# A change to a kernel

A Trainium2 kernel in raw Bass. Each change is traced through the code before it is run; then its result is given, and at the end why.

## The inputs

From the reference program:

~~~python
kernel_name = 'mk_flamingo_gated_d1_seqx_r2_8cf811'
~~~

The reference program's inputs, by name, type and shape:

~~~text
x: float32 [2, 2048, 512]
ctx_1024: float32 [2, 77, 512]
mask_BxS_ff1: float32 [2, 2048]
mask_BxS2_ik0: int32 [2, 77]
g_xattn: float32 [1]
g_ffn: float32 [1]
L0_xattn_Ws: float32 [512, 512]
L0_xattn_W: float32 [512, 512]
L0_xattn_w: float32 [512, 1]
L0_xattn_b: float32 [1, 512]
L0_xattn_Wcw: float32 [1, 512]
L0_xattn_bcw: float32 [1]
L0_xattn_Wcb: float32 [1, 512]
L0_xattn_bcb: float32 [1]
L0_ffn_clip_x: float32 [1]
L0_ffn_clip_down: float32 [1]
L0_ffn_w_gate: float32 [1408, 512]
L0_ffn_w_up: float32 [1408, 512]
L0_ffn_w_down: float32 [512, 1408]
~~~

## The kernel

This version passes the check below. Parts that the changes do not touch are left out, as marked.

~~~python
import concourse.bass as bass
from concourse import mybir
from contextlib import ExitStack
def flamingo_gated_block(nc, x, ctx_in, q_mask, g_xattn, g_ffn, Ws, W, w, b, Wcw, bcw, Wcb, bcb,
                         clip_x, clip_down, w_gate, w_up, w_down, out, h_spill):
    f32 = mybir.dt.float32
    bf16 = mybir.dt.bfloat16
    i32 = mybir.dt.int32
    ALU = mybir.AluOpType
    ACT = mybir.ActivationFunctionType
    AX = mybir.AxisListType.X
    B, S, D = x.shape
    T = ctx_in.shape[1]
    I = w_gate.shape[0]
    P = 128
    TILES = B * S // P
    EC = D // P
    IC = I // P
    RB = B * S // 512
    QB = S // 512
    BTL = 4
    SLOTS = 6
    SPILLED = RB - SLOTS
    C4 = 4
    TG = -(-T // C4)
    UNITS = 2 * (TG - 1) + 1
    BODIES = (TG - 1) // 2
    DIRECT = 14
    SUMMED = UNITS - 2
    NEG = -1e30
    PAD = -3e38
    EPS = 1e-5
    QMAX = 127.0
    MAGIC = 12582912.0
    x_rows = x.rearrange("b s d -> (b s) d")
    out_rows = out.rearrange("b s d -> (b s) d")
    x_tiles = x_rows.rearrange("(t p) d -> p t d", p=P)
    stack = ExitStack()
    with stack:
        def sb(name, shape, dt=f32):
            return stack.enter_context(nc.sbuf_tensor(name, shape, dt))
        def sem(name):
            return stack.enter_context(nc.semaphore(name))
        big = sb("big", [P, SLOTS * IC * 512])
        XF = TILES * D
        xf = big[:, 0:XF].rearrange("p (t c) -> p t c", t=TILES)
        TH = 4 * C4 * 2 * 512
        th = big[:, XF:XF + TH].rearrange("p (s j e f) -> p s j e f", s=4, j=C4, e=2)
        th_last = big[:, XF + 2 * TH // 4:XF + 2 * TH // 4 + EC * 512].rearrange("p (e f) -> p e f", e=EC)
        rho_sb = big[:, XF + TH:XF + TH + 512]
# ... lines 51 to 60 left out
        wcb_bc = early[:, 1024:1024 + 2 * EC * P].rearrange("p (c k m) -> p c k m", c=2, k=EC)
        wd = sb("wd", [P, IC, D], bf16)
        aux = sb("aux", [P, 7680])
        w_sb = aux[:, 0:2048].rearrange("p (k e) -> p k e", k=EC)
        xn = aux[:, 2048:3072].rearrange("p (s c) -> p s c", s=2)
        xnT = aux[:, 3072:4096].rearrange("p (s k c) -> p s k c", s=2, k=EC)
        wstage = aux[:, 4096:4096 + I]
        wq_sb = aux[:, 5504:5504 + I // 2].bitcast(bf16)
        e_sb = aux[:, 6272:6272 + 4 * C4 * TG].rearrange("p (t j g) -> p t j g", t=BTL, j=C4)
        prod = aux[:, 6656:6656 + 4 * C4 * TG].rearrange("p (t j g) -> p t j g", t=BTL, j=C4)
        sd_bc = aux[:, 4096:4608].rearrange("p (k c) -> p k c", k=EC)
        xqT = aux[:, 0:2048].bitcast(bf16).rearrange("p (s k r) -> p s k r", s=2, k=EC)
        xt = aux[:, 2048:3584].rearrange("p (s c) -> p s c", s=3)
        xu = aux[:, 3584:4608].rearrange("p (s c) -> p s c", s=2)
        sg = aux[:, 4608:5632].rearrange("p (s c) -> p s c", s=2)
        xq = aux[:, 5632:6144].bitcast(bf16).rearrange("p (s c) -> p s c", s=2)
        y = aux[:, 6144:7168].rearrange("p (s c) -> p s c", s=2)
        scol = aux[:, 7168:7680]
        ident = sb("ident", [P, P])
        identb = sb("identb", [P, P], bf16)
        bcast = sb("bcast", [P, P])
        atxt = sb("atxt", [P, EC, B * T])
        crow = sb("crow", [P, 2, B, C4, TG])
        wslide = sb("wslide", [P, EC, 63])
        wst = sb("wst", [P, 2, EC, 32])
# ... lines 86 to 93 left out
        negm = sb("negm", [P, B])
        bn = sb("bn", [P, TILES, 6])
        mean = sb("mean", [P, TILES])
        var = sb("var", [P, TILES])
        rstd = sb("rstd", [P, TILES])
        ta = sb("ta", [P, TILES])
        tb = sb("tb", [P, TILES])
        mxn = sb("mxn", [P, TILES])
        mstd = sb("mstd", [P, TILES])
        smx = sb("smx", [P, BTL])
        den = sb("den", [P, TILES])
        num = sb("num", [P, 2, TILES])
        gate_ws = sb("gate_ws", [P, 2, TILES])
        resA = sb("resA", [P, TILES])
        resB = sb("resB", [P, TILES])
        alpha = sb("alpha", [P, TILES])
        beta = sb("beta", [P, TILES])
        gmax = sb("gmax", [P, 4])
        wsc = sb("wsc", [P, 4])
        sgu = sb("sgu", [P, IC, 2])
        sgux = sb("sgux", [P, IC, 2])
        sd = sb("sd", [P, EC])
        hm = sb("hm", [P, RB * IC])
        ps = stack.enter_context(nc.psum_tensor("ps", [P, 8 * 512], f32))
        def bank(k):
            return ps[:, k * 512:(k + 1) * 512]
        def bankb(k):
            return bank(k).bitcast(bf16)
        SCORE, SOFTB, TB, PB, WB = 0, 1, (2, 3), (4, 5), (6, 7)
        FIRST = (4, 5, 6, 7)
        y_ready = sem("y_ready")
        out_stored = [sem(f"out_stored{k}") for k in range(2)]
        x_in = [sem(f"x_in{k}") for k in range(TILES // 4)]
        w_in = sem("w_in")
        text_in = sem("text_in")
# ... lines 129 to 150 left out
        tile_projected = sem("tile_projected")
        xnT_ready = sem("xnT_ready")
# ... lines 153 to 168 left out
        dve_chain = sem("dve_chain")
        stats_ready = sem("stats_ready")
        xn_ready = sem("xn_ready")
        wc_spread = sem("wc_spread")
        txt_transposed = sem("txt_transposed")
        txt_copied = sem("txt_copied")
        txt_projected = sem("txt_projected")
        atxt_ready = sem("atxt_ready")
        crow_projected = sem("crow_projected")
        crow_ready = sem("crow_ready")
        rho_copied = sem("rho_copied")
        rho_transposed = sem("rho_transposed")
        smx_ready = sem("smx_ready")
        soft_step = sem("soft_step")
        den_ready = sem("den_ready")
        wt_step = sem("wt_step")
        wq_transposed = sem("wq_transposed")
        wq_copied = sem("wq_copied")
        mstd_step = sem("mstd_step")
        sd_spread = sem("sd_spread")
        max_spread = sem("max_spread")
        max_transposed = sem("max_transposed")
        sd_transposed = sem("sd_transposed")
        scol_ready = sem("scol_ready")
# ... lines 193 to 197 left out
        NC = len(cuts)
        GU_BLOCKS, D_BLOCKS = QB + 1, EC // 2
        assert B == 2 and 2 * GU_BLOCKS + 1 == IC and GU_BLOCKS + D_BLOCKS + 1 == RB
        GU_DMAS = 2 * 16
        D_DMAS = 16
        def blocks(eng, part):
            part(0, 0, 0, "gu", 0, 0)
            with eng.Fori(1, QB) as q:
                part(q, 0, 0, "gu", 2 * q, 2 * q)
            part(QB, 1, 0, "gu", 2 * QB, 2 * QB)
            with eng.Fori(GU_BLOCKS, RB - 1) as q:
                part(q, 1, 1, "d", 2 * q, 2 * q - 2 * GU_BLOCKS)
            part(RB - 1, 1, 1, "last", IC + EC - 1, IC - 1)
        def store_out(sp, n):
            rb, j = order2[n // 4], n % 4
            sp.wait_ge(y_ready, n + 1)
            sp.dma_start(out_rows[(4 * rb + j) * P:(4 * rb + j + 1) * P, :], y[:, n % 2, :])\
              .then_inc(out_stored[n % 2], 16)
        @block.sync
        def _(sp):
            def x_block(g):
                sp.dma_start(xf[:, 4 * g:4 * g + 4, :], x_tiles[:, 4 * g:4 * g + 4, :]).then_inc(x_in[g], 16)
# ... lines 220 to 225 left out
            sp.dma_start(ws_sb, Ws.rearrange("(k p) e -> p k e", p=P)).then_inc(text_in, 16)
            sp.dma_start(w_sb, W.rearrange("(k p) e -> p k e", p=P)).then_inc(w_in, 16)
            for g in range(1, RB):
                x_block(g)
            def weight_in(kind, row, job):
                if not (isinstance(job, int) and job == 0):
                    sp.wait_ge(wq_ready, job)
                if kind == "d":
                    sp.dma_start(wstage[:, :], w_down[bass.ds(row * P, P), :]).then_inc(wt_in, 16)
                else:
                    sp.dma_start(wstage[:, 0:D], w_gate[bass.ds(row * P, P), :]).then_inc(wt_in, 16)
                    sp.dma_start(wstage[:, D:2 * D], w_up[bass.ds(row * P, P), :]).then_inc(wt_in, 16)
            weight_in("gu", 0, 0)
            with sp.Fori(1, 2 * GU_BLOCKS) as k:
# ... lines 240 to 253 left out
            for n in range(TILES):
                q, j = n // 4, n % 4
                rb = order2[q]
                m = TILES + n
                sp.wait_ge(x1_ready, n - 2) if n >= 3 else sp.wait_ge(xu_ready, TILES - 2 + n)
                sp.dma_start(xt[:, m % 3, :], x_rows[(4 * rb + j) * P:(4 * rb + j + 1) * P, :])\
                  .then_inc(xt_in[m % 3], 16)
# ... lines 261 to 271 left out
            for s in range(2):
                sp.wait_ge(out_stored[s], 16 * (TILES // 2))
        @block.gpsimd
        def _(pool):
# ... lines 276 to 282 left out
            nc.gpsimd.memset(zeros[:, :], 0.0).then_inc(consts_ready, 1)
            nc.gpsimd.memset(crow[:, :, :, :, :], 0.0).then_inc(consts_ready, 1)
            for c, src in enumerate((g_xattn, g_ffn, clip_x, clip_down, bcw, bcb)):
                pool.dma_start(scal[:, c:c + 1], src.partition_broadcast(P)).then_inc(scal_in, 16)
# ... lines 287 to 290 left out
            pool.wait_ge(cols_ready, 1)
            nc.gpsimd.tensor_copy(wslide[:, :, 31:32], wcol.unsqueeze(2)).then_inc(consts_ready, 1)
            pool.wait_ge(consts_ready, 4)
            def stationaries(q, g, slot, first=False):
                if not first:
                    pool.wait_ge(scored, UNITS * q + 2 * g - 1)
                nc.gpsimd.tensor_copy(wst[:, slot, :, :], wslide[:, :, bass.ds(g * (-1) + 31, 32)]).then_inc(wst_ready, 1)
            def part(q, bt, prev_bt, kind, job, row):
                start = 0
                if isinstance(q, int) and q == 0:
                    stationaries(0, 0, 0, True)
                    stationaries(0, 1, 1, True)
                    start = 1
                with pool.Fori(start, TG // 2) as i:
                    for s in range(2):
                        stationaries(q, 2 * i + s, s)
# ... lines 307 to 313 left out
        def _(act):
            for i in range(BTL):
                act.wait_ge(xn_transposed, i + 1)
                nc.scalar.activation(xnT0[:, :, i * P:(i + 1) * P], bank(TB[i % 2]).rearrange("p (k c) -> p k c", k=EC),
                                     ACT.Identity).then_inc(xnT_ready, 1)
            for e in range(EC):
                act.wait_ge(tile_projected, e + 1)
                nc.scalar.activation(xf[:, 0:BTL, e * P:(e + 1) * P],
                                     bank(FIRST[e]).rearrange("p (t c) -> p t c", t=BTL), ACT.Identity)\
                  .then_inc(feat_ready, 1)
            def tanh_unit(n, slot):
                act.wait_ge(sums_ready, n + 1)
                nc.scalar.activation(th[:, slot, :, :, :], th[:, slot, :, :, :], ACT.Tanh).then_inc(tanh_done, 1)
            def part(q, bt, prev_bt, kind, job, row):
                for u in range(4):
                    tanh_unit(SUMMED * q + u, u)
# ... lines 330 to 336 left out
                def direct_unit(h):
                    n = DIRECT + 16 * h
                    act.wait_ge(scored, UNITS * q + n - 3)
                    for j in range(C4):
                        for e in range(2):
                            ch = 2 * (DIRECT % 2) + e
                            last = nc.scalar.activation(
                                th[:, DIRECT % 4, j, e, :].rearrange("p (t c) -> p t c", t=BTL),
                                xf[:, bass.ds(BTL * q, BTL), ch * P:(ch + 1) * P], ACT.Tanh,
                                bias=atxt[:, ch, bass.ds(32 * h + (4 * (DIRECT // 2) + bt * T + j), 1)])
                    last.then_inc(tanh_done, 1)
# ... lines 348 to 365 left out
            def scale_x(n):
                act.wait_ge(xt_in[n % 3], 16 * (n // 3 + 1))
                if n >= 2:
                    act.wait_ge(xq_ready, n - 1)
                nc.scalar.activation(xu[:, n % 2, :], xt[:, n % 3, :], ACT.Identity, bias=beta[:, n:n + 1],
                                     scale=alpha[:, n:n + 1]).then_inc(xu_ready, 1)
            def copy_xqT(n):
                rb, j = n // 4, n % 4
                act.wait_ge(xq_transposed, n + 1)
                if rb >= 2 and j == 0:
                    act.wait_ge(up_done, IC * (rb - 1))
                nc.scalar.activation(xqT[:, rb % 2, :, j * P:(j + 1) * P],
                                     bankb(6 + n % 2)[:, 0:D].rearrange("p (k c) -> p k c", k=EC),
                                     ACT.Identity).then_inc(xqT_ready, 1)
# ... lines 380 to 397 left out
            def scale_h(q, c):
                if q >= SLOTS and c == 0:
                    act.wait_ge(h_loaded[q - SLOTS], 16 * NC)
                part = h_slots[:, slot2[q], cuts[c][0]:cuts[c][1], :]
                nc.scalar.activation(part, part, ACT.Copy, scale=gmax[:, 3:4], bias=MAGIC).then_inc(hu_ready, 1)
            def residual(n):
                m = TILES + n
                rb, j = order2[n // 4], n % 4
                g = 4 * rb + j
                act.wait_ge(xt_in[m % 3], 16 * (m // 3 + 1))
                if n >= 2:
                    act.wait_ge(y_ready, n - 1)
                nc.scalar.activation(xu[:, n % 2, :], xt[:, m % 3, :], ACT.Identity, bias=resB[:, g:g + 1],
                                     scale=resA[:, g:g + 1]).then_inc(x1_ready, 1)
# ... lines 412 to 419 left out
        def _(dve):
            steps = [0]
            def link(ins):
                steps[0] += 1
                ins.then_inc(dve_step, 1)
                dve.wait_ge(dve_step, steps[0])
            v = nc.vector
            def move(dst, src):
                return v.tensor_scalar(dst, src, 1.0, None, ALU.mult)
            def chained(lead, ops):
                for k, op in enumerate(ops):
                    if k:
                        dve.wait_ge(dve_chain, lead + k)
                    ins = op()
                    ins.then_inc(dve_chain, 1)
            def rsqrt_ops(o, a, tmp):
                ops = [lambda: v.tensor_scalar(tmp.bitcast(i32), a.bitcast(i32), 1, None, ALU.logical_shift_right),
                       lambda: v.tensor_scalar(o.bitcast(i32), tmp.bitcast(i32), -1.0, float(0x5f3759df),
                                               ALU.mult, ALU.add)]
                for _ in range(3):
                    ops += [lambda: v.tensor_tensor(tmp, o, o, ALU.mult),
                            lambda: v.scalar_tensor_tensor(tmp, tmp, -0.5, a, ALU.mult, ALU.mult),
                            lambda: v.scalar_tensor_tensor(o, tmp, 1.5, o, ALU.add, ALU.mult)]
                return ops
            def mean_rstd_ops(s):
                st, mn, vr, rs, a, c = bn[:, s, :], mean[:, s], var[:, s], rstd[:, s], ta[:, s], tb[:, s]
                return [lambda: v.tensor_tensor(mn, st[:, :, 1], st[:, :, 4], ALU.add),
                        lambda: v.tensor_scalar(mn, mn, 0.5, None, ALU.mult),
                        lambda: v.tensor_tensor(a, st[:, :, 1], st[:, :, 4], ALU.subtract),
                        lambda: v.scalar_tensor_tensor(a, a, 0.25, a, ALU.mult, ALU.mult),
                        lambda: v.tensor_tensor(c, st[:, :, 2], st[:, :, 5], ALU.add),
                        lambda: v.scalar_tensor_tensor(vr, c, 1.0 / D, a, ALU.mult, ALU.add),
                        lambda: v.tensor_scalar(c, vr, EPS, None, ALU.add)] + rsqrt_ops(rs, c, a)
            SHARED = tuple(u for u in range(4) if u != DIRECT % 4)
            STAT = 7 + 2 + 3 * 3
            def row_stats(t):
                v.bn_stats(bn[:, bass.ds(t, 1), :].squeeze(1), xf[:, bass.ds(t, 1), :].squeeze(1)).then_inc(stats_ready, 1)
            def block_stats(q, n, turn, read=True):
                if read:
                    for t in range(BTL * q, BTL * (q + n)):
                        row_stats(t)
                dve.wait_ge(stats_ready, BTL * (q + n))
                chained(STAT * turn, mean_rstd_ops(slice(BTL * q, BTL * (q + n))))
            v.memset(negm[:, :], PAD)
            def normalise(i, s, turn):
                dve.wait_ge(dve_chain, STAT * turn + STAT)
                v.tensor_scalar(xn[:, s, :], xf[:, bass.ds(i, 1), :].squeeze(1), mean[:, bass.ds(i, 1)],
                                rstd[:, bass.ds(i, 1)], ALU.subtract, ALU.mult).then_inc(xn_ready, 1)
                dve.wait_ge(xn_ready, i + 1)
                v.tensor_reduce(mxn[:, bass.ds(i, 1)], xn[:, s, :], AX, ALU.max, apply_absolute_value=True)
            dve.wait_ge(cols_transposed, 1)
            v.tensor_copy(cols16[:, :, :], bank(SOFTB)[:, 0:4 * EC].rearrange("p (c k) -> p c k", c=4)).then_inc(cols_ready, 1)
            dve.wait_ge(x_in[0], 16)
            block_stats(0, 1, 0)
            normalise(0, 0, 0)
            normalise(1, 1, 0)
            dve.wait_ge(cols_ready, 1)
            v.tensor_copy(wcb_bc, cwcol.unsqueeze(3).to_broadcast([P, 2, EC, P])).then_inc(wc_spread, 1)
            dve.wait_ge(txt_transposed, 1)
            v.tensor_copy(txtT[:, 0:2, :], bank(0)[:, 0:2 * B * T].rearrange("p (k n) -> p k n", k=2))
            v.tensor_copy(txtT[:, 2:4, :], bank(1)[:, 0:2 * B * T].rearrange("p (k n) -> p k n", k=2))\
             .then_inc(txt_copied, 1)
            for i in range(2, BTL):
                dve.wait_ge(xn_transposed, i - 1)
                normalise(i, i % 2, 0)
            def text_bias(half):
                dve.wait_ge(txt_projected, half + 1)
                for e in range(2 * half, 2 * half + 2):
                    v.tensor_scalar(atxt[:, e, :], bank(half)[:, (e % 2) * B * T:(e % 2 + 1) * B * T],
                                    bcol[:, e:e + 1], None, ALU.add).then_inc(atxt_ready, 1)
            text_bias(0)
            def sum_unit(q, bt, n, g, half, slot, back):
                wait = n - back
                if not isinstance(wait, int) or wait > 0:
                    dve.wait_ge(scored, wait)
                for j in range(C4):
                    for e in range(2):
                        ch = 2 * half + e
                        last = v.tensor_scalar(th[:, slot, j, e, :].rearrange("p (t c) -> p t c", t=BTL),
                                               xf[:, bass.ds(BTL * q, BTL), ch * P:(ch + 1) * P],
                                               atxt[:, ch, bass.ds(4 * g + bt * T + j, 1)], None, ALU.add)
                last.then_inc(sums_ready, 1)
            def soft_rho(q, bt):
                dve.wait_ge(scored, UNITS * q + UNITS)
                v.tensor_scalar(rho_sb, bank(SCORE), negm[:, bt:bt + 1], None, ALU.add)\
                 .then_inc(rho_copied, 1)
            def view(t):
                return t.rearrange("p (t j g) -> p t j g", t=BTL, j=C4)[:, :, :, 0:TG]
            def soft_shift(q):
                dve.wait_ge(rho_transposed, q + 1)
                v.tensor_reduce(smx[:, :], view(bank(SOFTB)), mybir.AxisListType.XY, ALU.max).then_inc(smx_ready, 1)
                dve.wait_ge(smx_ready, q + 1)
                v.tensor_tensor(e_sb, view(bank(SOFTB)), smx[:, :].unsqueeze(2).unsqueeze(3).to_broadcast([P, BTL, C4, TG]),
                                ALU.subtract).then_inc(shifted, 1)
            def soft_sums(q, bt):
                dve.wait_ge(exp_done, q + 1)
                cols = bass.ds(BTL * q, BTL)
                e3 = e_sb.rearrange("p t j g -> p t (j g)")
                p3 = prod.rearrange("p t j g -> p t (j g)")
                for c in range(2):
                    cr = crow[:, c, bt, :, :].rearrange("p j g -> p (j g)").unsqueeze(1).to_broadcast([P, BTL, C4 * TG])
                    if c == 1:
                        dve.wait_ge(soft_step, 4 * q + 2)
                    v.tensor_tensor(p3, e3, cr, ALU.mult).then_inc(soft_step, 1)
                    dve.wait_ge(soft_step, 4 * q + 1 + 2 * c)
                    v.tensor_reduce(num[:, c, cols], p3, AX, ALU.add).then_inc(soft_step, 1)
                v.tensor_reduce(den[:, cols], e3, AX, ALU.add).then_inc(den_ready, 1)
            def quantise_weights(kind, job):
                parts, width = (1, I) if kind == "d" else (2, 2 * D)
                lead = 4 * job
                step = width // parts
                whole = wstage[:, 0:width]
                before = 2 * GU_BLOCKS
                if kind == "d":
                    dve.wait_ge(wt_in, D_DMAS * job + (GU_DMAS * before - D_DMAS * before + D_DMAS))
                elif kind == "last":
                    dve.wait_ge(wt_in, GU_DMAS * (before + 1) + D_DMAS * EC)
                else:
                    dve.wait_ge(wt_in, GU_DMAS * job + GU_DMAS)
                def scaled():
                    for c in range(parts):
                        part = wstage[:, c * step:(c + 1) * step]
                        last = v.tensor_scalar(part, part, wsc[:, 2 + c:3 + c], MAGIC, ALU.mult, ALU.add)
                    return last
                for k, op in enumerate((
                        lambda: v.tensor_reduce(wsc[:, 0:parts], whole.rearrange("p (c d) -> p c d", c=parts), AX,
                                                ALU.max, apply_absolute_value=True),
                        lambda: v.tensor_scalar(wsc[:, 0:parts], wsc[:, 0:parts], 1.0 / QMAX, None, ALU.mult),
                        lambda: v.reciprocal(wsc[:, 2:2 + parts], wsc[:, 0:parts]),
                        scaled)):
                    if k:
                        dve.wait_ge(wt_step, lead + k)
                    op().then_inc(wt_step, 1)
                dve.wait_ge(wt_step, lead + 4)
                v.tensor_scalar(wq_sb[:, 0:width], whole, MAGIC, QMAX, ALU.subtract, ALU.min).then_inc(wq_ready, 1)
            def keep_scales(kind, row):
                if kind == "d":
                    move(sd[:, bass.ds(row, 1)], wsc[:, 0:1])
                else:
                    move(sgu[:, bass.ds(row, 1), :].squeeze(1), wsc[:, 0:2])
            def copy_weights(kind, job, row):
                dve.wait_ge(wq_transposed, job + 1)
                if kind == "d":
                    move(wd[:, 0:8, bass.ds(row * P, P)], bankb(WB[0]).rearrange("p (j c) -> p j c", j=8))
                    move(wd[:, 8:IC, bass.ds(row * P, P)], bankb(WB[1])[:, 0:(IC - 8) * P]
                         .rearrange("p (j c) -> p j c", j=IC - 8)).then_inc(wq_copied, 1)
                else:
                    move(wgu8[:, :, bass.ds(row * P, P)], bankb(WB[0]).rearrange("p (j c) -> p j c", j=2 * EC))\
                        .then_inc(wq_copied, 1)
            def copy_xnT(i, s):
                dve.wait_ge(xn_transposed, i + 1)
                v.tensor_copy(xnT[:, s, :, :], bank(TB[s]).rearrange("p (k c) -> p k c", k=EC)).then_inc(xnT_ready, 1)
            def copy_feat(i, s):
                dve.wait_ge(tile_projected, i + 1)
                move(xf[:, bass.ds(i, 1), :], bank(PB[s]).unsqueeze(1)).then_inc(feat_ready, 1)
            def fill(q, bt, i, u):
                g = 2 * i + u // 2
                sum_unit(q, bt, UNITS * q + 4 * i + u, g, u % 2, u, 2 if isinstance(i, int) and i == 0 and u < 3 else 3)
            def body(q, bt, i, units=range(4)):
                for u in units:
                    fill(q, bt, i, u)
            def dve_part(q, bt, prev_bt, kind, job, row):
                last_block = kind == "last"
                wkind = kind
                first_block = isinstance(q, int) and q == 0
                if first_block:
                    dve.wait_ge(feat_ready, 2)
                    dve.wait_ge(atxt_ready, 2)
                    fill(0, 0, 0, 0)
                    text_bias(1)
                    dve.wait_ge(feat_ready, EC)
                    dve.wait_ge(atxt_ready, EC)
                    fill(0, 0, 0, 1)
                else:
                    fill(q, bt, 0, 0)
                    fill(q, bt, 0, 1)
# ... lines 596 to 600 left out
                if first_block:
                    dve.wait_ge(mask_in, 16 * C4)
                    for j in range(C4):
                        n = (T - j + C4 - 1) // C4
# ... lines 605 to 613 left out
                    dve.wait_ge(x_in[1], 16)
                    block_stats(1, 1, 1)
                if last_block:
                    soft_sums(q - 1, prev_bt)
                    body(q, bt, 1)
                    quantise_weights("last", job)
                    keep_scales("gu", row)
                    body(q, bt, 2)
                    v.tensor_scalar(mstd[:, :], var[:, :], EPS, None, ALU.add).then_inc(mstd_step, 1)
                    dve.wait_ge(mstd_step, 1)
                    v.tensor_tensor(mstd[:, :], mstd[:, :], rstd[:, :], ALU.mult).then_inc(mstd_step, 1)
                    dve.wait_ge(mstd_step, 2)
                    v.tensor_tensor(mstd[:, :], mstd[:, :], mxn[:, :], ALU.mult)
                    dve.wait_ge(gates_ready, 1)
                    v.tensor_scalar(sig[:, :], sig[:, :], 1.0, None, ALU.add).then_inc(mstd_step, 1)
                    dve.wait_ge(mstd_step, 3)
                    v.reciprocal(sig[:, :], sig[:, :])
                    body(q, bt, 3, SHARED)
                    copy_weights("gu", job, row)
                    v.tensor_copy(sd_bc, sd[:, :].unsqueeze(2).to_broadcast([P, EC, P])).then_inc(sd_spread, 1)
                    for i in range(4, BODIES):
                        body(q, bt, i, SHARED if i == 7 else range(4))
                else:
                    if first_block:
                        for g in range(2, RB):
                            dve.wait_ge(x_in[g], 16)
                    with dve.Fori(0, 2) as h:
                        per = BTL * (RB - 2) // 8
                        def more_stats(k):
                            if first_block:
                                for t in range(per):
                                    row_stats(h * (4 * per) + (2 * BTL + per * k + t))
                        tile = BTL * (q + 1) + 2 * h
                        turn = 1 if first_block else 2
                        normalise(tile, 0, turn)
                        body(q, bt, 4 * h + 1)
                        more_stats(0)
                        copy_xnT(tile, 0)
                        fill(q, bt, 4 * h + 2, 0)
                        fill(q, bt, 4 * h + 2, 1)
                        normalise(tile + 1, 1, turn)
                        fill(q, bt, 4 * h + 2, 2)
                        fill(q, bt, 4 * h + 2, 3)
                        more_stats(1)
                        copy_feat(tile, 0)
                        copy_xnT(tile + 1, 1)
                        fill(q, bt, 4 * h + 3, 0)
                        fill(q, bt, 4 * h + 3, 1)
                        quantise_weights(wkind, job + h)
                        keep_scales(wkind, row + h)
                        fill(q, bt, 4 * h + 3, 3)
                        more_stats(2)
                        copy_feat(tile + 1, 1)
                        fill(q, bt, 4 * h + 4, 0)
                        fill(q, bt, 4 * h + 4, 1)
                        more_stats(3)
                        copy_weights(wkind, job + h, row + h)
                        fill(q, bt, 4 * h + 4, 2)
                        fill(q, bt, 4 * h + 4, 3)
                for u in range(2):
                    sum_unit(q, bt, UNITS * q + 4 * BODIES + u, 2 * BODIES, u, u, 3)
                dve.wait_ge(scored, UNITS * q + UNITS - 4)
                for e in range(EC):
                    last = v.tensor_scalar(th_last[:, e, :].rearrange("p (t c) -> p t c", t=BTL),
                                           xf[:, bass.ds(BTL * q, BTL), e * P:(e + 1) * P],
                                           atxt[:, e, bt * T + T - 1:bt * T + T], None, ALU.add)
                last.then_inc(sums_ready, 1)
                if first_block:
                    block_stats(2, RB - 2, 2, read=False)
                elif not last_block:
                    soft_sums(q - 1, prev_bt)
            blocks(dve, dve_part)
            soft_rho(RB - 1, B - 1)
            soft_shift(RB - 1)
            soft_sums(RB - 1, B - 1)
            dve.wait_ge(den_ready, RB)
            dve.wait_ge(soft_step, 4 * RB)
            link(v.reciprocal(den[:, :], den[:, :]))
            v.tensor_tensor(num[:, :, :], num[:, :, :], den[:, :].unsqueeze(1).to_broadcast([P, 2, TILES]), ALU.mult)\
             .then_inc(soft_done, 1)
            dve.wait_ge(ws_ready, 1)
            link(v.tensor_tensor(ta[:, :], gate_ws[:, 0, :], rstd[:, :], ALU.mult))
            link(v.tensor_scalar(resA[:, :], ta[:, :], tg[:, 0:1], 1.0, ALU.mult, ALU.add))
            link(v.tensor_tensor(resB[:, :], resA[:, :], resA[:, :], ALU.mult))
            link(v.tensor_tensor(resB[:, :], resB[:, :], var[:, :], ALU.mult))
            link(v.tensor_scalar(resB[:, :], resB[:, :], EPS, None, ALU.add))
            for op in rsqrt_ops(alpha[:, :], resB[:, :], tb[:, :]):
                link(op())
            link(v.tensor_tensor(alpha[:, :], alpha[:, :], resA[:, :], ALU.mult))
            link(v.tensor_tensor(tb[:, :], mstd[:, :], alpha[:, :], ALU.mult))
            def scale_of(src, c, turn):
                link(v.tensor_reduce(gmax[:, 0:1], src, AX, ALU.max, apply_absolute_value=True))
                v.tensor_copy(bcast[:, :], gmax[:, 0:1].to_broadcast([P, P])).then_inc(max_spread, 1)
                dve.wait_ge(max_transposed, turn)
                link(v.tensor_reduce(gmax[:, 1:2], bank(6)[:, 0:P], AX, ALU.max))
                link(v.tensor_scalar(gmax[:, 2:3], gmax[:, 1:2], sig[:, c:c + 1], 1.0 / QMAX, ALU.mult, ALU.mult))
                link(v.reciprocal(gmax[:, 3:4], gmax[:, 2:3]))
# ... lines 711 to 714 left out
            def quantise_x(n):
                dve.wait_ge(xu_ready, n + 1)
                link(v.tensor_scalar(xu[:, n % 2, :], xu[:, n % 2, :], MAGIC, MAGIC + QMAX, ALU.add, ALU.min))
                if n >= 2:
                    dve.wait_ge(xq_transposed, n - 1)
                v.tensor_scalar(xq[:, n % 2, :], xu[:, n % 2, :], MAGIC - QMAX - 1.0, MAGIC, ALU.max, ALU.subtract)\
                 .then_inc(xq_ready, 1)
# ... lines 722 to 747 left out
            def quantise_h(q, c):
                c0, c1 = cuts[c]
                part = h_slots[:, slot2[q], c0:c1, :]
                dve.wait_ge(hu_ready, NC * q + c + 1)
                link(v.tensor_scalar(part, part, MAGIC + QMAX, MAGIC - QMAX - 1.0, ALU.min, ALU.max))
                if q >= 2:
                    dve.wait_ge(down_done, 4 * (q - 1))
                v.tensor_scalar(hq[:, q % 2, c0:c1, :], part, MAGIC, None, ALU.subtract).then_inc(hq_ready, 1)
# ... lines 756 to 766 left out
        @block.tensor
        def _(pe):
            mm = nc.tensor.matmul
            def transpose_rows(i, s):
                pe.wait_ge(xn_ready, i + 1)
                for k in range(EC):
                    last = nc.tensor.transpose(bank(TB[s])[:, k * P:(k + 1) * P], xn[:, s, k * P:(k + 1) * P],
                                               ident[:, :])
                last.then_inc(xn_transposed, 1)
            def project_rows(i, s):
                pe.wait_ge(xnT_ready, i + 1)
                if not (isinstance(i, int) and i < 2):
                    pe.wait_ge(feat_ready, i - 1)
                for e in range(EC):
                    for k in range(EC):
                        last = mm(bank(PB[s])[:, e * P:(e + 1) * P], w_sb[:, k, e * P:(e + 1) * P],
                                  xnT[:, s, k, :], start=(k == 0), stop=(k == EC - 1))
                last.then_inc(tile_projected, 1)
            pe.wait_ge(consts_ready, 1)
            pe.wait_ge(cols_in, 64)
            nc.tensor.transpose(bank(SOFTB)[:, 0:4 * EC], rows16[:, :], ident[0:4 * EC, 0:4 * EC]).then_inc(cols_transposed, 1)
            transpose_rows(0, 0)
            transpose_rows(1, 1)
            pe.wait_ge(text_in, 32)
            pe.wait_ge(cols_ready, 1)
            for k in range(EC):
                for bt in range(B):
# ... lines 794 to 796 left out
            last.then_inc(txt_transposed, 1)
            for i in range(2, BTL):
                pe.wait_ge(xnT_ready, i - 1)
                transpose_rows(i, i % 2)
            def project_text(half):
                for e in range(2 * half, 2 * half + 2):
                    for k in range(EC):
                        last = mm(bank(half)[:, (e % 2) * B * T:(e % 2 + 1) * B * T],
                                  ws_sb[:, k, e * P:(e + 1) * P], txtT[:, k, :], start=(k == 0), stop=(k == EC - 1))
                last.then_inc(txt_projected, 1)
            def project_first(e):
                for k in range(EC):
                    last = mm(bank(FIRST[e]), w_sb[:, k, e * P:(e + 1) * P], xnT0[:, k, :], start=(k == 0),
                              stop=(k == EC - 1))
                last.then_inc(tile_projected, 1)
            pe.wait_ge(txt_copied, 1)
            project_text(0)
            pe.wait_ge(w_in, 16)
            pe.wait_ge(xnT_ready, BTL)
            project_first(0)
            project_first(1)
# ... lines 818 to 828 left out
            def open_scores(q):
                if not (isinstance(q, int) and q == 0):
                    pe.wait_ge(rho_copied, q)
                for j in range(C4):
                    mm(bank(SCORE)[32 * j:32 * j + 32, :], zeros[:, :], w_sb[:, 0, :], start=True, stop=True,
                       skip_group_check=True)
            def score_unit(n, grp, half, slot, wslot):
                if half == 0:
                    pe.wait_ge(wst_ready, grp + 1)
                pe.wait_ge(tanh_done, n + 1)
                for e in range(2):
                    for j in range(C4):
                        last = mm(bank(SCORE)[32 * j:32 * j + 32, :], wst[:, wslot, 2 * half + e, :],
                                  th[:, slot, j, e, :], start=False, stop=True, skip_group_check=True)
                last.then_inc(scored, 1)
            def score_last(n, grp, wslot):
                pe.wait_ge(wst_ready, grp + 1)
                pe.wait_ge(tanh_done, n + 1)
                for e in range(EC):
                    last = mm(bank(SCORE)[0:32, :], wst[:, wslot, e, :], th_last[:, e, :], start=False, stop=True,
                              skip_group_check=True)
                last.then_inc(scored, 1)
            def transpose_scores(q):
                pe.wait_ge(rho_copied, q + 1)
                for t in range(BTL):
                    last = nc.tensor.transpose(bank(SOFTB)[:, t * P:(t + 1) * P], rho_sb[:, t * P:(t + 1) * P],
                                               ident[:, :])
                last.then_inc(rho_transposed, 1)
            def transpose_weights(kind, job):
                pe.wait_ge(wq_ready, job + 1)
                if kind == "d":
                    chunks = [(c // 8, (c % 8) * P, c * P) for c in range(IC)]
                else:
                    chunks = [(0, (2 * k + g) * P, g * D + k * P) for k in range(EC) for g in range(2)]
                for bk, col, src in chunks:
                    last = nc.tensor.transpose(bankb(WB[bk])[:, col:col + P], wq_sb[:, src:src + P], identb[:, :])
                last.then_inc(wq_transposed, 1)
            def body(q, i, units=range(4)):
                for u in units:
                    score_unit(UNITS * q + 4 * i + u, TG * q + 2 * i + u // 2, u % 2, u, u // 2)
            def part(q, bt, prev_bt, kind, job, row):
                last_block = kind == "last"
                wkind = kind
                open_scores(q)
                if not (isinstance(q, int) and q == 0):
                    transpose_scores(q - 1)
                body(q, 0)
                if last_block:
                    body(q, 1)
                    body(q, 2)
                    transpose_weights("gu", job)
                    with pe.Fori(3, BODIES) as i:
                        body(q, i)
                else:
                    with pe.Fori(0, 2) as h:
                        tile = BTL * (q + 1) + 2 * h
                        transpose_rows(tile, 0)
                        body(q, 4 * h + 1)
                        project_rows(tile, 0)
                        body(q, 4 * h + 2, (0, 1))
                        transpose_rows(tile + 1, 1)
                        body(q, 4 * h + 2, (2, 3))
                        body(q, 4 * h + 3, (0, 1))
                        project_rows(tile + 1, 1)
                        body(q, 4 * h + 3, (2, 3))
                        transpose_weights(wkind, job + h)
                        body(q, 4 * h + 4)
                for u in range(2):
                    score_unit(UNITS * q + 4 * BODIES + u, TG * q + 2 * BODIES, u, u, 0)
                score_last(UNITS * q + UNITS - 1, TG * q + TG - 1, 1)
            blocks(pe, part)
            transpose_scores(RB - 1)
            pe.wait_ge(sd_spread, 1)
            for j in range(EC):
                last = nc.tensor.transpose(bank(TB[0])[:, j * P:(j + 1) * P], sd_bc[:, j, :], ident[:, :])
            last.then_inc(sd_transposed, 1)
            pe.wait_ge(max_spread, 1)
            nc.tensor.transpose(bank(6)[:, 0:P], bcast[:, :], ident[:, :]).then_inc(max_transposed, 1)
            def transpose_xq(n):
                pe.wait_ge(xq_ready, n + 1)
                if n >= 2:
                    pe.wait_ge(xqT_ready, n - 1)
                for k in range(EC):
                    last = nc.tensor.transpose(bankb(6 + n % 2)[:, k * P:(k + 1) * P],
                                               xq[:, n % 2, k * P:(k + 1) * P], identb[:, :])
                last.then_inc(xq_transposed, 1)
# ... lines 915 to 919 left out
            for rb in range(RB):
                pe.wait_ge(xqT_ready, 4 * (rb + 1))
                for i in range(IC):
                    m = rb * IC + i
                    for g in range(2):
                        if m >= 3:
                            pe.wait_ge(silu_done if g == 0 else h_ready, m - 2)
                        for k in range(EC):
                            last = mm(bank(3 * g + m % 3), wgu8[:, 2 * k + g, i * P:(i + 1) * P],
                                      xqT[:, rb % 2, k, :], start=(k == 0), stop=(k == EC - 1))
                        last.then_inc(up_done if g else gate_done, 1)
                    if rb + 1 < RB and i in (2, 4, 6, 8):
                        transpose_xq(4 * (rb + 1) + i // 2 - 1)
# ... lines 933 to 947 left out
_INS = ['x', 'ctx_1024', 'mask_BxS2_ik0', 'g_xattn', 'g_ffn', 'L0_xattn_Ws', 'L0_xattn_W', 'L0_xattn_w',
        'L0_xattn_b', 'L0_xattn_Wcw', 'L0_xattn_bcw', 'L0_xattn_Wcb', 'L0_xattn_bcb', 'L0_ffn_clip_x',
        'L0_ffn_clip_down', 'L0_ffn_w_gate', 'L0_ffn_w_up', 'L0_ffn_w_down']
def kernel(**inputs):
# ... lines 952 to 957 left out
    for name in _INS:
        a = _np.ascontiguousarray(inputs[name])
        arrays[f"in_{name}_dram"] = a
        args.append(nc.dram_tensor(f"in_{name}_dram", a.shape, _mybir.dt.from_np(a.dtype), kind="ExternalInput").ap())
    shape = arrays["in_x_dram"].shape
    out = nc.dram_tensor("out_0_dram", shape, _mybir.dt.float32, kind="ExternalOutput").ap()
    ffn = arrays["in_L0_ffn_w_gate_dram"].shape[0]
    spill = nc.dram_tensor("hidden_spill", (2, 128, ffn // 128, 512), _mybir.dt.float32, kind="Internal").ap()
# ... lines 966 to 969 left out
~~~

## The check

Each version is built for the chip and then run in the instruction-level simulator with its race detector on. The run must end, and the outputs must be finite and agree with the reference within bounds. A version can fail by a data race, a semaphore race, a deadlock, NaN or inf, wrong values, a read of memory that it has not written, or a refusal by the build. The simulator fills memory that was never written with NaN and refuses most reads of bytes that still belong to an earlier tile.

## Change 1, to the kernel above

~~~diff
--- before.py
+++ after.py
@@ -25,7 +25,7 @@
     TG = -(-T // C4)
     UNITS = 2 * (TG - 1) + 1
     BODIES = (TG - 1) // 2
-    DIRECT = 14
+    DIRECT = 12
     SUMMED = UNITS - 2
     NEG = -1e30
     PAD = -3e38
@@ -67,7 +67,7 @@
         wstage = aux[:, 4096:4096 + I]
         wq_sb = aux[:, 5504:5504 + I // 2].bitcast(bf16)
         e_sb = aux[:, 6272:6272 + 4 * C4 * TG].rearrange("p (t j g) -> p t j g", t=BTL, j=C4)
-        prod = aux[:, 6656:6656 + 4 * C4 * TG].rearrange("p (t j g) -> p t j g", t=BTL, j=C4)
+        prod = aux[:, 6656:6656 + 2 * 4 * C4 * TG].rearrange("p (c t n) -> p c t n", c=2, t=BTL)
         sd_bc = aux[:, 4096:4608].rearrange("p (k c) -> p k c", k=EC)
         xqT = aux[:, 0:2048].bitcast(bf16).rearrange("p (s k r) -> p s k r", s=2, k=EC)
         xt = aux[:, 2048:3584].rearrange("p (s c) -> p s c", s=3)
@@ -101,8 +101,9 @@
         mxn = sb("mxn", [P, TILES])
         mstd = sb("mstd", [P, TILES])
         smx = sb("smx", [P, BTL])
-        den = sb("den", [P, TILES])
-        num = sb("num", [P, 2, TILES])
+        block_sums = sb("block_sums", [P, 3, BTL])
+        soft = sb("soft", [P, 3, TILES])
+        num, den = soft[:, 0:2, :], soft[:, 2, :]
         gate_ws = sb("gate_ws", [P, 2, TILES])
         resA = sb("resA", [P, TILES])
         resB = sb("resB", [P, TILES])
@@ -180,7 +181,6 @@
         rho_transposed = sem("rho_transposed")
         smx_ready = sem("smx_ready")
         soft_step = sem("soft_step")
-        den_ready = sem("den_ready")
         wt_step = sem("wt_step")
         wq_transposed = sem("wq_transposed")
         wq_copied = sem("wq_copied")
@@ -465,14 +465,16 @@
                 dve.wait_ge(dve_chain, STAT * turn + STAT)
                 v.tensor_scalar(xn[:, s, :], xf[:, bass.ds(i, 1), :].squeeze(1), mean[:, bass.ds(i, 1)],
                                 rstd[:, bass.ds(i, 1)], ALU.subtract, ALU.mult).then_inc(xn_ready, 1)
-                dve.wait_ge(xn_ready, i + 1)
+            def row_max(i, s):
                 v.tensor_reduce(mxn[:, bass.ds(i, 1)], xn[:, s, :], AX, ALU.max, apply_absolute_value=True)
             dve.wait_ge(cols_transposed, 1)
             v.tensor_copy(cols16[:, :, :], bank(SOFTB)[:, 0:4 * EC].rearrange("p (c k) -> p c k", c=4)).then_inc(cols_ready, 1)
             dve.wait_ge(x_in[0], 16)
             block_stats(0, 1, 0)
-            normalise(0, 0, 0)
-            normalise(1, 1, 0)
+            for i in range(2):
+                normalise(i, i, 0)
+                dve.wait_ge(xn_ready, i + 1)
+                row_max(i, i)
             dve.wait_ge(cols_ready, 1)
             v.tensor_copy(wcb_bc, cwcol.unsqueeze(3).to_broadcast([P, 2, EC, P])).then_inc(wc_spread, 1)
             dve.wait_ge(txt_transposed, 1)
@@ -482,6 +484,8 @@
             for i in range(2, BTL):
                 dve.wait_ge(xn_transposed, i - 1)
                 normalise(i, i % 2, 0)
+                dve.wait_ge(xn_ready, i + 1)
+                row_max(i, i % 2)
             def text_bias(half):
                 dve.wait_ge(txt_projected, half + 1)
                 for e in range(2 * half, 2 * half + 2):
@@ -513,17 +517,15 @@
                                 ALU.subtract).then_inc(shifted, 1)
             def soft_sums(q, bt):
                 dve.wait_ge(exp_done, q + 1)
-                cols = bass.ds(BTL * q, BTL)
                 e3 = e_sb.rearrange("p t j g -> p t (j g)")
-                p3 = prod.rearrange("p t j g -> p t (j g)")
-                for c in range(2):
-                    cr = crow[:, c, bt, :, :].rearrange("p j g -> p (j g)").unsqueeze(1).to_broadcast([P, BTL, C4 * TG])
-                    if c == 1:
-                        dve.wait_ge(soft_step, 4 * q + 2)
-                    v.tensor_tensor(p3, e3, cr, ALU.mult).then_inc(soft_step, 1)
-                    dve.wait_ge(soft_step, 4 * q + 1 + 2 * c)
-                    v.tensor_reduce(num[:, c, cols], p3, AX, ALU.add).then_inc(soft_step, 1)
-                v.tensor_reduce(den[:, cols], e3, AX, ALU.add).then_inc(den_ready, 1)
+                cr = crow[:, :, bt, :, :].rearrange("p c j g -> p c (j g)")
+                v.tensor_tensor(prod, e3.unsqueeze(1).to_broadcast([P, 2, BTL, C4 * TG]),
+                                cr.unsqueeze(2).to_broadcast([P, 2, BTL, C4 * TG]), ALU.mult).then_inc(soft_step, 1)
+                v.tensor_reduce(block_sums[:, 2, :], e3, AX, ALU.add)
+                dve.wait_ge(soft_step, 3 * q + 1)
+                v.tensor_reduce(block_sums[:, 0:2, :], prod, AX, ALU.add).then_inc(soft_step, 1)
+                dve.wait_ge(soft_step, 3 * q + 2)
+                move(soft[:, :, bass.ds(BTL * q, BTL)], block_sums[:, :, :]).then_inc(soft_step, 1)
             def quantise_weights(kind, job):
                 parts, width = (1, I) if kind == "d" else (2, 2 * D)
                 lead = 4 * job
@@ -569,6 +571,7 @@
             def copy_xnT(i, s):
                 dve.wait_ge(xn_transposed, i + 1)
                 v.tensor_copy(xnT[:, s, :, :], bank(TB[s]).rearrange("p (k c) -> p k c", k=EC)).then_inc(xnT_ready, 1)
+                row_max(i, s)
             def copy_feat(i, s):
                 dve.wait_ge(tile_projected, i + 1)
                 move(xf[:, bass.ds(i, 1), :], bank(PB[s]).unsqueeze(1)).then_inc(feat_ready, 1)
@@ -632,44 +635,39 @@
                     copy_weights("gu", job, row)
                     v.tensor_copy(sd_bc, sd[:, :].unsqueeze(2).to_broadcast([P, EC, P])).then_inc(sd_spread, 1)
                     for i in range(4, BODIES):
-                        body(q, bt, i, SHARED if i == 7 else range(4))
+                        body(q, bt, i, SHARED if i == DIRECT // 4 + 4 else range(4))
                 else:
                     if first_block:
                         for g in range(2, RB):
                             dve.wait_ge(x_in[g], 16)
                     with dve.Fori(0, 2) as h:
-                        per = BTL * (RB - 2) // 8
-                        def more_stats(k):
-                            if first_block:
-                                for t in range(per):
-                                    row_stats(h * (4 * per) + (2 * BTL + per * k + t))
+                        per = BTL * (RB - 2) // 2
+                        def units(first, last):
+                            for n in range(first, last):
+                                if 4 + n != DIRECT:
+                                    fill(q, bt, 4 * h + 1 + n // 4, n % 4)
+                                if first_block and n < per:
+                                    row_stats(h * per + (2 * BTL + n))
                         tile = BTL * (q + 1) + 2 * h
                         turn = 1 if first_block else 2
                         normalise(tile, 0, turn)
-                        body(q, bt, 4 * h + 1)
-                        more_stats(0)
+                        units(0, 4)
                         copy_xnT(tile, 0)
-                        fill(q, bt, 4 * h + 2, 0)
-                        fill(q, bt, 4 * h + 2, 1)
                         normalise(tile + 1, 1, turn)
-                        fill(q, bt, 4 * h + 2, 2)
-                        fill(q, bt, 4 * h + 2, 3)
-                        more_stats(1)
-                        copy_feat(tile, 0)
+                        units(4, 8)
                         copy_xnT(tile + 1, 1)
-                        fill(q, bt, 4 * h + 3, 0)
-                        fill(q, bt, 4 * h + 3, 1)
                         quantise_weights(wkind, job + h)
                         keep_scales(wkind, row + h)
-                        fill(q, bt, 4 * h + 3, 3)
-                        more_stats(2)
+                        units(8, 12)
+                        copy_feat(tile, 0)
+                        units(12, 14)
+                        copy_weights(wkind, job + h, row + h)
+                        units(14, 16)
                         copy_feat(tile + 1, 1)
-                        fill(q, bt, 4 * h + 4, 0)
-                        fill(q, bt, 4 * h + 4, 1)
-                        more_stats(3)
-                        copy_weights(wkind, job + h, row + h)
-                        fill(q, bt, 4 * h + 4, 2)
-                        fill(q, bt, 4 * h + 4, 3)
+                if first_block:
+                    block_stats(2, RB - 2, 2, read=False)
+                elif not last_block:
+                    soft_sums(q - 1, prev_bt)
                 for u in range(2):
                     sum_unit(q, bt, UNITS * q + 4 * BODIES + u, 2 * BODIES, u, u, 3)
                 dve.wait_ge(scored, UNITS * q + UNITS - 4)
@@ -686,8 +684,7 @@
             soft_rho(RB - 1, B - 1)
             soft_shift(RB - 1)
             soft_sums(RB - 1, B - 1)
-            dve.wait_ge(den_ready, RB)
-            dve.wait_ge(soft_step, 4 * RB)
+            dve.wait_ge(soft_step, 3 * RB)
             link(v.reciprocal(den[:, :], den[:, :]))
             v.tensor_tensor(num[:, :, :], num[:, :, :], den[:, :].unsqueeze(1).to_broadcast([P, 2, TILES]), ALU.mult)\
              .then_inc(soft_done, 1)
@@ -773,15 +770,15 @@
                     last = nc.tensor.transpose(bank(TB[s])[:, k * P:(k + 1) * P], xn[:, s, k * P:(k + 1) * P],
                                                ident[:, :])
                 last.then_inc(xn_transposed, 1)
-            def project_rows(i, s):
-                pe.wait_ge(xnT_ready, i + 1)
-                if not (isinstance(i, int) and i < 2):
+            def project_rows(i, s, e):
+                if e == 0:
+                    pe.wait_ge(xnT_ready, i + 1)
                     pe.wait_ge(feat_ready, i - 1)
-                for e in range(EC):
-                    for k in range(EC):
-                        last = mm(bank(PB[s])[:, e * P:(e + 1) * P], w_sb[:, k, e * P:(e + 1) * P],
-                                  xnT[:, s, k, :], start=(k == 0), stop=(k == EC - 1))
-                last.then_inc(tile_projected, 1)
+                for k in range(EC):
+                    last = mm(bank(PB[s])[:, e * P:(e + 1) * P], w_sb[:, k, e * P:(e + 1) * P],
+                              xnT[:, s, k, :], start=(k == 0), stop=(k == EC - 1))
+                if e == EC - 1:
+                    last.then_inc(tile_projected, 1)
             pe.wait_ge(consts_ready, 1)
             pe.wait_ge(cols_in, 64)
             nc.tensor.transpose(bank(SOFTB)[:, 0:4 * EC], rows16[:, :], ident[0:4 * EC, 0:4 * EC]).then_inc(cols_transposed, 1)
@@ -884,14 +881,14 @@
                         tile = BTL * (q + 1) + 2 * h
                         transpose_rows(tile, 0)
                         body(q, 4 * h + 1)
-                        project_rows(tile, 0)
-                        body(q, 4 * h + 2, (0, 1))
                         transpose_rows(tile + 1, 1)
-                        body(q, 4 * h + 2, (2, 3))
-                        body(q, 4 * h + 3, (0, 1))
-                        project_rows(tile + 1, 1)
-                        body(q, 4 * h + 3, (2, 3))
+                        for u in range(4):
+                            body(q, 4 * h + 2, (u,))
+                            project_rows(tile, 0, u)
                         transpose_weights(wkind, job + h)
+                        for u in range(4):
+                            body(q, 4 * h + 3, (u,))
+                            project_rows(tile + 1, 1, u)
                         body(q, 4 * h + 4)
                 for u in range(2):
                     score_unit(UNITS * q + 4 * BODIES + u, TG * q + 2 * BODIES, u, u, 0)
~~~

### Trace

1. The hunks, in order.
- `DIRECT` 14 to 12: direct tanh unit, `th` slot, `atxt` column, `SHARED`.
- `prod` doubles, as a (c, t, n) view of `aux`.
- `block_sums` and `soft` are new; `num` and `den` become views of `soft`.
- `den_ready` is removed.
- `row_max` is split out of `normalise`: called explicitly for tiles 0 to 3, and from `copy_xnT` for the rest.
- `soft_sums` is rewritten, with three `soft_step` increments instead of four.
- The last block's test becomes `i == DIRECT // 4 + 4`.
- The DVE loop is reordered through `units`, and statistics are spread over it. `block_stats(2, ...)` and `soft_sums(q - 1, ...)` move before the last sums.
- The final wait is `3 * RB`.
- `project_rows` is cut by `e`, and PE interleaves it with scoring (banks 0, 2 to 5, 6, 7).

2. Sizes. The assertions with RB = 2*QB give QB = 4, RB = 8, GU_BLOCKS = 5, IC = 11; D = 512, EC = 4, TILES = 32. The loop covers bodies 1 to 8, so BODIES = 9; the tail has two units plus a last one, so UNITS = 39, TG = 20, T = 77.

3. DIRECT = 12. Is each unit produced exactly once? On DVE, `4 + n != DIRECT` skips n = 8, which is body 4h+3, unit 0, index 16h+12. ACT computes `n = DIRECT + 16 * h`, slot 0, half 0, channels 0 and 1, and column 32h + 24, which is 4g for g = 6 + 8h. In the last block, body 3 with `SHARED = (1, 2, 3)` skips unit 12, and i = 7 skips unit 28. Each block has 37 sums, equal to `SUMMED`.
Slot reuse: `act.wait_ge(scored, UNITS * q + n - 3)` at n = 12 asks for 9, so unit 8 is scored. The next slot 0 fill, 16, asks for 13, so unit 12 is scored. The ACT loop that calls `direct_unit` is partly left out; the printed indices agree.

4. DVE against PE, h = 0, q = 1, tiles 8 and 9.
- PE: transpose tile 8, body 1, transpose tile 9, then body 2 interleaved with the four column groups of tile 8, weights, body 3 with tile 9, body 4.
- DVE: normalise 8, body 1, copy 8, normalise 9, body 2, copy 9, quantise, body 3, feature 8, units 16 and 17, copy weights, units 18 and 19, feature 9.
- Can PE stop before transposing tile 9 while DVE needs it? DVE's body 1 fills need at most unit 3 scored, and normalise 9 follows. PE has scored body 1 by then, so it proceeds.
- Project tile 8 needs `xnT_ready` 9, given before body 2's fills, and `feat_ready` 7, already given.
- PE's weight transpose needs `wq_ready`, given before body 3's fills. Fill 16 needs unit 12, which PE scores after that transpose.
- Project tile 9 needs `xnT_ready` 10 and `feat_ready` 8, both present. Feature 9 is read after all four groups, whose interleaved scores use units 12 to 15, already summed or direct.
- h = 1 repeats with tiles 10 and 11. q = 6 gives tiles 28 to 31. No cycle is found in the printed waits.

5. Banks and buffers under the new order. Transposes of tile i+2 need its `xn_ready`, which follows DVE's `copy_xnT` of tile i. `xnT` slot 0 is rewritten only after feature tile-2 waited `tile_projected`. Bank 4 is rewritten after `feat_ready`; DVE reads bank 4 for tile 8 while PE writes bank 5. Weight banks 6 and 7 are rewritten only after `wq_ready` of the next job, issued behind `copy_weights` of the previous one. Scoring between groups e touches bank 0 only, and within one group the k loop is unbroken. A `start` clears bits and not data per the Trainium skill's PSUM page, so finished column groups in bank 4 survive.

6. `row_max` in `copy_xnT`: does it read `xn` before completion? It follows `dve.wait_ge(xn_transposed, i + 1)`, and PE reached that only after `pe.wait_ge(xn_ready, i + 1)`, so the write is complete. The next write of slot s is a whole h later with cross-engine waits between. Tiles 0 to 3 wait `xn_ready` explicitly; tiles 4 to 31 come through `copy_xnT`. All 32 columns of `mxn` are covered.

7. Statistics. `per` = 24/2 = 12; rows are 8 + 12h + n for n = 0 to 11, so 8 to 31 once each. `stats_ready` reaches 4 + 4 + 24 = 32, as `block_stats(2, 6, 2)` asks. At h = 0, `copy_feat` touches tiles 4 and 5 only, at h = 1 tiles 6 and 7, so raw rows 8 up are intact. The chain starts at 36 and ends at 54, which matches turn 2's wait.

8. `soft_sums`. Operands: e3 is [2 step 0],[4 step 80],[80]; cr is [2 step 160],[4 step 0],[80]; the output is contiguous. Three free dims are also used by `soft_shift` in the same instruction. `prod` reduces to [P, 2, 4]; e3 reduces to [P, 4]. Counts at q = 0: multiply 1, reduce 2, move 3; at q = 7: 22, 23, 24 = `3 * RB`. Is `block_sums[:, 2, :]` complete before the move? Its reduce has no increment, but it precedes the reduce whose increment gives 3q + 2, and the Trainium skill's PSUM page calls the VectorE queue strict FIFO. The stronger completion argument is that the intermediate waits leave the den reduce ahead of an instruction that starts only after the DRAIN described on the VectorE page. `soft` is written for all eight blocks (7 in the parts, 1 after) before `reciprocal`.

9. Moved `soft_sums(q - 1)`: it waits `exp_done` q. The last block already calls it before body 1, so the exponential there needs no later unit. Blocks 1 to 6 call it after body 8. ACT's placement in `part` is left out, but nothing printed makes it depend on the tail sums.

10. `prod` space. 6656 + 2*4*4*20 = 7296. `scol = aux[:, 7168:7680]` starts at 7168, so 128 columns now overlap; before, prod ended at 6976. Does anything hold scol while prod is live? scol comes from the transposed down scales, available at `sd_transposed`, which PE raises after `transpose_scores(RB - 1)`. Blocks 0 to 6 are therefore clear. For `soft_sums(RB - 1)` the writer matters: if DVE copies it after this call, the call's own `soft_step` waits close it; if ACT copies it right after its last exponential, the copy meets prod with nothing ordering the two. The line writing `scol` is left out, so this stays open. `e_sb` ends at 6592, below prod; `y` is final-phase only.

11. Weighing. Counters, slots, banks and statistics close. The one exposed access is the last `prod` write over columns 7168 to 7295 against the copy into `scol`. No printed line orders or breaks it, and a fault there would be a data race. The riskiest printed access, the late `row_max`, closes at `dve.wait_ge(xn_transposed, i + 1)`. The forecast is a pass, with a substantial reservation for the overlap.

Verdict before the run: it passes the check (chance of passing: 62 in 100).

### Result

The version failed with a data race.

~~~text
RaceCondition: Single-core race (core 0)
READ(mean) without proper synchronization with prior op WRITE(mean) which is DVE instruction #436, but this READ is only synchronized with DVE instructions through #414.
Prior Instruction I-3500 : DVE TensorTensor wait:S[stats_ready]>=32 out=[dt.float32@mean_set+8:[[32, 128], [1, 24]]] in=[dt.float32@bn_set+49:[[192, 128], [6, 24]], dt.float32@bn_set+52:[[192, 128], [6, 24]]] op=AluOpType.add  update:S[dve_chain]++1
Current Instruction I-3502 : DVE TensorScalarPtr wait:S[dve_chain]>=37 out=[dt.float32@mean_set+8:[[32, 128], [1, 24]]] in=[dt.float32@mean_set+8:[[32, 128], [1, 24]], 0.5] op0=AluOpType.mult reverse0=False op1=AluOpType.bypass reverse1=False apply_transpose=False is_tensor_scalar_addr=False is_scalar_tensor_tensor=False is_tensor_tensor_scan=False negate_second_output=False  update:S[dve_chain]++1
~~~

## Trying a fix

The message shows turn 2 of the statistics chain: the wait is `dve_chain` >= 37, over columns 8 to 31 of `mean`. Each `chained` call adds 18, so turns 0 and 1 leave 36, and the first op of turn 2 makes 37. The change inserts `block_stats(2, RB - 2, 2, read=False)` before the tail sums, but no hunk removes the old `if first_block` / `elif not last_block` pair after `last.then_inc(sums_ready, 1)`. The early call brings the count to 54. The late call again waits for 37, already met, so the 0.5 multiply may read `mean` before the repeated add has completed. The same leftover calls `soft_sums(q - 1, prev_bt)` twice in blocks 1 to 6, spoiling the `soft_step` counts. Each call must occur once. Removing the late pair keeps the intended move and cures both.

~~~diff
--- before.py
+++ after.py
@@ -677,8 +677,4 @@
                                            atxt[:, e, bt * T + T - 1:bt * T + T], None, ALU.add)
                 last.then_inc(sums_ready, 1)
-                if first_block:
-                    block_stats(2, RB - 2, 2, read=False)
-                elif not last_block:
-                    soft_sums(q - 1, prev_bt)
             blocks(dve, dve_part)
             soft_rho(RB - 1, B - 1)
~~~

With one call, turn 2 starts at 36 and its waits 37 to 53 each require the preceding op; normalise's 54 is exact. `soft_sums` then runs for blocks 0 to 5, 6 and 7, so `soft_step` ends at 24, equal to `3 * RB`. The early call needs an exponential whose place on ACT is left out, though the last block asks for it even earlier. The larger remaining risk is `prod` overlapping columns 7168 to 7295 of `scol`, whose writer is not printed. A pass is likelier. Chance of passing: 76 in 100.

The patched version passed the check.

The pass confirms that one call of each is enough and that the early placement works in the simulator; the patched version was not run on a chip. The patch cures the fault and gives up nothing the trace names as intended. Deleting the inserted pair instead would likely cure it too, at the price of the move. The forecast's `scol` concern rested on a left-out writer, and the check reported nothing there.

## Why change 1 failed

The rule comes from the message and the code: a wait for at least a count does not hold for work issued after the increments that already met it. Before the change a single call made each wait exact.

A chip would likely be harmed. The VectorE page of the Trainium skill says that the DRAIN does not make a same-engine read-after-write safe. A stale read would halve an already finished mean.

The trace in hindsight. Step 9 treats `soft_sums(q - 1)` as "Moved", and step 1 says both calls "move before the last sums". Neither checked for a removal. The kernel prints the old calls after `last.then_inc(sums_ready, 1)`, and the hunk with the new calls stops short of them without a `-` line.

For the failing version step 7's "ends at 54" is therefore false: the chain reaches 72. Step 8's "22, 23, 24" is false too. Blocks 1 to 6 make 12 calls, the last block one and the tail one, so 14 calls give 42 increments. Step 11's "Counters, slots, banks and statistics close" and its "one exposed access" inherit the same error. With the leftover pair gone, the counts of steps 7 and 8 hold.

Step 8 also rests the order of `block_sums[:, 2, :]` on the DRAIN, which the VectorE page warns against for read-after-write. Better support is step 8's other ground: the second reduce follows this one in the strict FIFO queue, and the move waits on `soft_step` for the second reduce's increment, 3q + 2.

The `scol` overlap left open in step 10 is unchanged in the patched version, which passed.

To carry over. When a diff appears to move a call that waits on absolute semaphore counts, find the `-` line for the old site. If it is missing, count the increments with both calls, since the second call's waits may already be met and then do not wait for that call's own operations.
